# A change to a kernel

A Trainium2 kernel in raw Bass. Each change is traced through the code before it is run; then its result is given, and at the end why.

## The inputs

From the reference program:

~~~python
kernel_name = 'mk_perceiver_d2_seqx_r4_7ed8b7'
~~~

The reference program's inputs, by name, type and shape:

~~~text
x: float32 [16, 64, 256]
ctx_768: float32 [16, 1601, 192]
mask_BxS_bf1: bool [16, 64]
mask_BxS2_bf1: bool [16, 1601]
L0_xattn_Wq: float32 [256, 256]
L0_xattn_bq: float32 [256]
L0_xattn_Wk: float32 [192, 256]
L0_xattn_bk: float32 [256]
L0_xattn_Wv: float32 [192, 256]
L0_xattn_bv: float32 [256]
L0_xattn_Wo: float32 [256, 256]
L0_xattn_bo: float32 [256]
L0_attn_Wh: float32 [256, 256]
L0_attn_bh: float32 [256]
L0_attn_Wq: float32 [256, 256]
L0_attn_bq: float32 [256]
L0_attn_Wk: float32 [256, 256]
L0_attn_bk: float32 [256]
L0_attn_Wv: float32 [256, 256]
L0_attn_bv: float32 [256]
L0_attn_beta: float32 [256]
L0_attn_ln_w: float32 [256]
L0_attn_ln_b: float32 [256]
L0_attn_Wo: float32 [256, 256]
L0_attn_bo: float32 [256]
L0_ffn_gate_w: float32 [16, 256]
L0_ffn_w_gate: float32 [16, 256, 128]
L0_ffn_w_up: float32 [16, 256, 128]
L0_ffn_w_down: float32 [16, 128, 256]
L0_ffn_ws_gate: float32 [256, 128]
L0_ffn_ws_up: float32 [256, 128]
L0_ffn_ws_down: float32 [128, 256]
L1_xattn_Wq: float32 [256, 128]
L1_xattn_Wk: float32 [192, 128]
L1_xattn_Wv: float32 [192, 256]
L1_xattn_W_film_in: float32 [256, 512]
L1_xattn_b_film_in: float32 [512]
L1_xattn_W_film_out: float32 [256, 512]
L1_xattn_b_film_out: float32 [512]
L1_xattn_g_norm_in: float32 [256]
L1_xattn_b_norm_in: float32 [256]
L1_xattn_g_norm_out: float32 [256]
L1_xattn_b_norm_out: float32 [256]
L1_xattn_g_ffn: float32 [256]
L1_xattn_b_ffn: float32 [256]
L1_xattn_W1: float32 [256, 1024]
L1_xattn_b1: float32 [1024]
L1_xattn_W2: float32 [1024, 256]
L1_xattn_b2: float32 [256]
L1_xattn_log_dt: float32 [256]
L1_xattn_A_re: float32 [256, 64]
L1_xattn_A_im: float32 [256, 64]
L1_xattn_C_re: float32 [256, 64]
L1_xattn_C_im: float32 [256, 64]
L1_xattn_D_skip: float32 [256]
L1_xattn_mod_gate: float32 []
L1_attn_q_w: float32 [256, 256]
L1_attn_k_w: float32 [256, 256]
L1_attn_v_w: float32 [256, 256]
L1_attn_w1: float32 [32, 256]
L1_attn_w2: float32 [1024, 32]
L1_attn_conv_w: float32 [1024, 3]
L1_attn_bt_w: float32 [32, 256]
L1_attn_bt_b: float32 [32]
L1_attn_o_w: float32 [256, 512]
L1_attn_omega: float32 [1, 1, 1, 2]
L1_attn_phi: float32 [1, 1, 1, 2]
L1_ffn_gate_w: float32 [256, 8]
L1_ffn_w1: float32 [8, 256, 1024]
L1_ffn_w2: float32 [8, 1024, 256]
~~~

## The kernel

This version passes the check below. Parts that the changes do not touch are left out, as marked.

~~~python
from contextlib import ExitStack
import concourse.bass as bass
from concourse import mybir
ALU = mybir.AluOpType
ACT = mybir.ActivationFunctionType
AX = mybir.AxisListType
F32 = mybir.dt.float32
U32 = mybir.dt.uint32
U8 = mybir.dt.uint8
ds = bass.ds
P = 128
B, T, D = 16, 64, 256
TILES = B * T // P
KD = D // P
C, CH = 192, 96
# ... lines 16 to 21 left out
def width(c):
    return P if c < KC - 1 else KLAST
# ... lines 24 to 85 left out
class LayerNorm:
    def __init__(self, core, stack, name, transposed=True, source=None, affine=None):
        self.core, self.name = core, name
        self.source, self.affine = source or core.x, affine
        nc = core.nc
        sb = lambda n, s: stack.enter_context(nc.sbuf_tensor(f"{name}_ln_{n}", s, F32))
# ... lines 92 to 127 left out
    def scalar(self, act):
# ... lines 129 to 133 left out
        for g in range(TILES // 2):
            act.wait_ge(self.turned, g + 1)
            if self.affine:
                gain, bias, loaded, count = self.affine
                act.wait_ge(loaded, count)
                for k in range(KD):
                    a.activation(self.xnT[:, k, 2 * g * P:(2 * g + 2) * P],
                                 self.core.psum[:, g, k * 2 * P:(k + 1) * 2 * P], ACT.Identity,
                                 bias=bias[:, k:k + 1], scale=gain[:, k:k + 1]).then_inc(self.xnT_ready, 1)
                continue
            a.activation(self.xnT[:, :, 2 * g * P:(2 * g + 2) * P],
                         self.core.psum[:, g, :].rearrange("p (k n) -> p k n", k=KD),
                         ACT.Copy).then_inc(self.xnT_ready, 1)
def start(core):
    nc, x_in = core.nc, core.ins["x"]
    loaded, made = core.sem("start_x_loaded"), core.made
    with nc.Block() as block:
        @block.sync
        def _(sp):
            sp.dma_start(core.x[:], x_in).then_inc(loaded, 16)
            sp.wait_ge(loaded, 16)
        @block.gpsimd
        def _(pool):
            nc.gpsimd.memset(core.ident[:], 0.0).then_inc(made, 1)
            nc.gpsimd.memset(core.ones[:], 1.0).then_inc(made, 1)
            nc.gpsimd.memset(core.zero[:], 0.0).then_inc(made, 1)
            pool.wait_ge(made, 3)
            nc.gpsimd.affine_select(out=core.ident[:], in_=core.ident[:], compare_op=ALU.not_equal, fill=1.0,
                                    base=0, pattern=[[-1, P]], channel_multiplier=1).then_inc(made, 1)
            pool.wait_ge(made, 4)
def finish(core, out):
    nc = core.nc
    stored = core.sem("finish_stored")
    with nc.Block() as block:
        @block.gpsimd
        def _(pool):
            core.zero_last_stage(pool)
        @block.sync
        def _(sp):
            sp.dma_start(out, core.x[:]).then_inc(stored, 16)
            sp.wait_ge(stored, 16)
def cross_attention(core):
    nc, ins, ps, flat = core.nc, core.ins, core.psum, core.flat
    DH, STEPS = 16, 7
    FILL, PV = 6, 7
    KSPLITS = [(0, 401), (401, 802), (802, 1203), (1203, NK)]
    with ExitStack() as stack:
        sb = lambda n, s: stack.enter_context(nc.sbuf_tensor(f"xa_{n}", s, F32))
        sem = lambda n: core.sem(f"xa_{n}")
        ln = LayerNorm(core, stack, "xa")
        wq, wo = sb("wq", [P, KD, D]), sb("wo", [P, 4, D])
        wk, wv = sb("wk", [CH, 2, D]), sb("wv", [CH, 2, D])
        bq, bk, bv = sb("bq", [P, KD]), sb("bk", [P, KD]), sb("bv", [P, 4])
# ... lines 187 to 200 stand in the diff
        q_ps, q_sb, bias_scaled, bo_ps, bo_ready = (sem(n) for n in
            ("q_in_psum", "q_ready", "bq_scaled", "bv_projected", "bo_ready"))
        ctx_loaded = [sem(f"ctx_loaded{i}") for i in range(2)]
        k_ps, k_sb, v_ps, v_sb = sem("k_in_psum"), sem("k_ready"), sem("v_in_psum"), sem("v_ready")
        masks, ones_made, qbd_ready = sem("masks_made"), sem("ones_made"), sem("qbd_ready")
        s_ps, max_step, max_ready = [sem(f"scores_in_psum{u}") for u in range(2)], sem("max_step"), sem("max_ready")
        t_ps, t_sb = sem("max_turned"), sem("shift_ready")
        st_ps, e_done, pv_done = [sem(f"scoresT_in_psum{u}") for u in range(2)], sem("exp_done"), sem("pv_done")
        own_ready, den_ps, den_step, y_ps, x_done = (sem(n) for n in
            ("own_ready", "den_in_psum", "den_step", "y_in_psum", "x_done"))
        QPS = 4
        block = stack.enter_context(nc.Block())
        def tiles(eng):
            yield 0
            with eng.Fori(1, TILES - 1) as i:
                yield i
            yield TILES - 1
        def chunks(d):
            return (2 * d, 2 * d + 1) if d < STEPS - 1 else (KC - 1,)
        QUADS = [("T", 0), ("S", 0), ("T", 1), ("S", 1), ("T", 2), ("S", 2), ("T", 3), ("S", 3), ("S", 4),
                 ("T", 4), ("S", 5), ("S", 6), ("T", 5), ("S", 7), ("T", 6)]
        GROUPS = {d: [] for d in range(STEPS)}
        for q, (kind, n) in enumerate(QUADS):
            if kind == "T":
                step = n
            else:
                GROUPS[step].append(n)
        def units(kind, n, more=True):
            q = QUADS.index((kind, n)) if more else n
            return 2 * q, 2 * q + 1
        def pair(unit):
            return 2 * (unit % 3)
        @block.sync
        def _(sp):
            for dst, name in ((wq, "xa_wq"), (wo, "xa_wo"), (wk, "xa_wk"), (wv, "xa_wv"), (bq, "xa_bq"),
                              (bk, "xa_bk"), (bv, "xa_bv"), (bo, "xa_bo")):
                sp.dma_start(dst[:], ins[name]).then_inc(w_loaded, 16)
            for i in first_then_loop(sp, TILES):
                for h in range(2):
                    if not isinstance(i, int):
                        sp.wait_ge(v_ps, 14 * i + 7 * h - 7)
# ... lines 242 to 253 left out
        def _(pe):
            mmul = nc.tensor.matmul
            ln.tensor(pe)
            pe.wait_ge(w_loaded, 8 * 16)
            for n in range(2):
                pe.wait_ge(ln.xnT_ready, 2 * n + 2)
                for m in range(KD):
                    for k in range(KD):
                        mm = mmul(ps[:, QPS + 2 * n + m, :], wq[:, k, m * P:(m + 1) * P],
                                  ln.xnT[:, k, n * 512:(n + 1) * 512], start=(k == 0), stop=(k == KD - 1))
                    mm.then_inc(q_ps, 1)
            for s in range(4):
                mm = mmul(ps[0:1, 0, 0:D], bv[:, s:s + 1], wo[:, s, :], start=(s == 0), stop=(s == 3))
            mm.then_inc(bo_ps, 1)
            pe.wait_ge(q_sb, 4)
            pe.wait_ge(bo_ready, 1)
            pe.wait_ge(ones_made, 2)
            pe.wait_ge(masks, 5)
            def k_group(tile, h, g, after):
                n, m = g // 2, g % 2
                if g == 0:
                    pe.wait_ge(ctx_loaded[h], 16 * tile + 16)
                pe.wait_ge(*after)
                a, z = KSPLITS[n]
                for k in range(2):
                    mm = mmul(ps[:, FILL, 0:z - a], wk[:, k, m * P:(m + 1) * P], ctxT[:, h, k, a:z],
                              start=(k == 0), stop=(k == 1))
                mm.then_inc(k_ps, 1)
            def v_group(h, g, after):
                pe.wait_ge(*after)
                for c in chunks(g):
                    for k in range(2):
                        mm = mmul(ps[0:width(c), FILL, (c % 2) * D:(c % 2 + 1) * D], ctxT[:, h, k, c * P:c * P + width(c)],
                                  wv[:, k, :], start=(k == 0), stop=(k == 1))
                mm.then_inc(v_ps, 1)
            def scores(h, g, units):
                n, m = g // 2, g % 2
                a, z = KSPLITS[n]
                for u in range(2):
                    for j in (2 * u, 2 * u + 1):
                        rows = slice(32 * j, 32 * j + 32)
                        mmul(ps[:, pair(units[u]) + j % 2, 0:z - a], qbd[rows, h, m].rearrange("p e t -> p (e t)"),
# ... lines 296 to 310 stand in the diff
                cs = chunks(d)
                for c in cs:
                    for m in range(2):
                        for e in range(2):
                            for j in range(4):
                                w, slot = width(c), 2 * m + e
                                at = (2 * (c % 2) + m) * P + e * T
                                mm = mmul(ps[32 * j:32 * j + 32, PV, slot * T:(slot + 1) * T], v1[0:w, c, 8 * m + 2 * j + e, :],
                                          probT[0:w, par, j // 2, j % 2, at:at + T], start=(c == 0 and slot == 0),
                                          stop=(c == KC - 1), skip_group_check=True)
                                if c == cs[-1] and slot == 3:
                                    mm.then_inc(pv_done, 1)
            def turn_max(b):
                pe.wait_ge(max_ready, b + 1)
                nc.tensor.transpose(ps[:, 0, 0:P], nmax[:], core.ident[:]).then_inc(t_ps, 1)
            def denominators(b):
                pe.wait_ge(own_ready, b + 1)
                mmul(ps[:, PV, 4 * T:8 * T], den_of[:].rearrange("p g r -> p (g r)"), own[:], start=True, stop=True
                     ).then_inc(den_ps, 1)
            def project(i, after):
                pe.wait_ge(den_step, 4 * i + 4)
                pe.wait_ge(*after)
                for s in range(4):
                    mmul(ps[:, FILL, 0:D], oT[:, s, :, :].rearrange("p a t -> p (a t)"), wo[:, s, :], start=(s == 0), stop=False)
                mmul(ps[:, FILL, 0:D], core.ones[:], bo[:], start=False, stop=True).then_inc(y_ps, 1)
            def banks_free(kind, n, b, more):
                if not more:
                    pe.wait_ge(e_done, 14 * b + 2 * n - 1)
                    return
                q = QUADS.index((kind, n))
                for back in (1, 2):
                    before = q - back
                    k2, n2 = QUADS[before % len(QUADS)]
                    age = 0 if before >= 0 else 1
                    if k2 == "T":
                        pe.wait_ge(e_done, 14 * (b - age) + 2 * n2 + back)
                    else:
                        pe.wait_ge(max_step, 16 * (b + 1 - age) + 2 * n2 + back)
            pe.wait_ge(qbd_ready, 1)
            for g in range(8):
                if g == 0:
                    k_group(0, 0, 0, (w_loaded, 8 * 16))
                    k_group(0, 0, 1, (k_sb, 1))
                pe.wait_ge(k_sb, g + 1)
                if g:
                    pe.wait_ge(max_step, 2 * g - 1)
                scores(0, g, (2 * g, 2 * g + 1))
                if g < 6:
                    k_group(0, 0, g + 2, (k_sb, g + 2))
                else:
                    v_group(0, g - 6, (k_sb, 8) if g == 6 else (v_sb, 1))
            k_group(0, 1, 0, (v_sb, 2))
            k_group(0, 1, 1, (k_sb, 9))
            v_group(0, 2, (k_sb, 10))
            v_group(0, 3, (v_sb, 3))
            turn_max(0)
            v_group(0, 4, (v_sb, 4))
            for i in range(TILES):
                first, final = isinstance(i, int) and i == 0, isinstance(i, int) and i == TILES - 1
                for h in range(2):
                    b = 2 * i + h
                    before, more, more2 = not (first and h == 0), not (final and h == 1), not final
                    hn, bn = 1 - h, b + 1
                    kb, vb, mb = 8 * b + 8, 7 * b + 7, 16 * b + 16
# ... lines 375 to 381 stand in the diff
                            pe.wait_ge(max_step, 16)
                        scoresT(h, d, units("T", d, more))
                        if d == 0:
                            v_group(h, 5, (x_done, i) if h == 1 and not first else (v_sb, vb - 2))
                        elif d == 1:
                            v_group(h, 6, (k_sb, kb + 3) if more else (v_sb, vb - 1))
                        elif more:
                            last = {2: kb + 4, 3: kb + 5, 4: kb + 7, 5: kb + 9 if more2 else kb + 8, 6: kb + 10}[d]
                            v_group(hn, d - 2, (k_sb, last) if d < 6 or more2 else (v_sb, vb + 4))
                        if more and d == 6:
                            turn_max(bn)
                        if d > 0 or before:
                            if d == 1 and before:
                                pe.wait_ge(den_step, 2 * b - 1)
                            if d == 6:
                                pe.wait_ge(v_sb, vb)
                            pe.wait_ge(e_done, 14 * b + 2 * d)
                            if d == 0 or d == 6 or not more:
                                weigh(d - 1 if d else STEPS - 1, 1 - par)
                        if d == 6 and h == 0 and before:
                            project(i - 1, (v_sb, vb + 5))
                        for g in GROUPS[d] if more else ():
                            if g == 0:
                                pe.wait_ge(qbd_ready, bn + 1)
                            pe.wait_ge(k_sb, kb + g + 1)
                            banks_free("S", g, b, more)
                            scores(hn, g, units("S", g))
                            values_out = {0: vb - 1, 1: vb, 2: vb + 1, 3: vb + 2, 5: vb + 3, 7: vb + 4}
                            after = (v_sb, values_out[g]) if g in values_out else (k_sb, kb + g + 2)
                            if g < 6:
                                k_group(i + h, hn, g + 2, after)
                            elif more2:
                                k_group(i + 1, h, g - 6, after)
                        if more and 0 < d < 6:
                            weigh(d - 1, 1 - par)
                        if d == 0 and before:
                            denominators(b - 1)
            pe.wait_ge(e_done, 14 * B)
            weigh(STEPS - 1, (1 + STEPS - 1) % 2)
            denominators(B - 1)
            project(TILES - 1, (v_sb, 7 * B))
        @block.scalar
        def _(act):
            a_ = nc.scalar
            ln.scalar(act)
            act.wait_ge(bias_scaled, 1)
            for n in range(2):
                for m in range(KD):
                    act.wait_ge(q_ps, 2 * n + m + 1)
                    a_.activation(qT[:, m, n * 512:(n + 1) * 512], ps[:, QPS + 2 * n + m, :], ACT.Identity,
                                  bias=bq[:, m:m + 1], scale=DH ** -0.5).then_inc(q_sb, 1)
            def keys(g_count, h, g):
                n, m = g // 2, g % 2
                act.wait_ge(k_ps, g_count)
                a, z = KSPLITS[n]
                a_.activation(kT[:, h, m, a:z], ps[:, FILL, 0:z - a], ACT.Identity, bias=bk[:, m:m + 1]).then_inc(k_sb, 1)
            def exponentials(b, d, par, units, h):
                w, n = (P, 512) if d < STEPS - 1 else (KLAST, 256)
                for u in range(2):
                    act.wait_ge(st_ps[u], 2 * (STEPS * b + d + 1))
                    at = pair(units[u])
                    a_.activation(probT[0:w, par, u, :, 0:n], ps[0:w, at:at + 2, 0:n], ACT.Exp,
# ... lines 444 to 450 stand in the diff
            for g in range(8):
                keys(g + 1, 0, g)
            for g in range(2):
                keys(g + 9, 1, g)
            shifts(0, 0)
            for i in tiles(act):
                first, final = isinstance(i, int) and i == 0, isinstance(i, int) and i == TILES - 1
                for h in range(2):
                    b = 2 * i + h
                    before, more, more2 = not (first and h == 0), not (final and h == 1), not final
                    hn, kb = 1 - h, 8 * b + 8
                    for d in range(STEPS):
                        par = (h + d) % 2
                        if d >= 2 or before:
                            act.wait_ge(pv_done, 4 * (STEPS * b + d - 1))
                        exponentials(b, d, par, units("T", d, more), h)
                        if d == 0 and before:
                            if not (first and h == 1):
                                act.wait_ge(den_step, 2 * b - 2)
                            outputs(b - 1)
                        for g in GROUPS[d] if more else ():
                            if g < 6:
                                keys(kb + g + 3, hn, g + 2)
                            elif more2:
                                keys(kb + g + 3, h, g - 6)
                        if more and d == 6:
                            shifts(b + 1, hn)
            act.wait_ge(den_step, 2 * B - 2)
            outputs(B - 1)
        @block.vector
        def _(dve):
            v = nc.vector
            ln.vector(dve)
            dve.wait_ge(w_loaded, 8 * 16)
            v.tensor_scalar(bq[:], bq[:], DH ** -0.5, None, ALU.mult).then_inc(bias_scaled, 1)
            halves = core.ident[:].rearrange("p (a b c) -> p b a c", b=2, c=16)
            v.reduce_sum(pair_mask[:, 0:1], halves[:, 0], AX.XY).then_inc(masks, 1)
            v.reduce_sum(pair_mask[:, 1:2], halves[:, 1], AX.XY).then_inc(masks, 1)
            strips = core.ident[:].rearrange("p (g r) -> p r g", r=32)
# ... lines 490 to 497 stand in the diff
            def spread(b, h):
                q = qT[:, :, ds(b * T, T)].unsqueeze(2).broadcast_to([P, 2, 2, T])
                v.tensor_tensor(qbd[:, h], q, pair_mask[:].unsqueeze(1).unsqueeze(3).broadcast_to([P, 2, 2, T]),
                                ALU.mult).then_inc(qbd_ready, 1)
            def maximum(b, g, units):
                n, m = g // 2, g % 2
                a, z = KSPLITS[n]
                for u in range(2):
                    dve.wait_ge(s_ps[u], 2 * (8 * b + 2 * n + m + 1))
                    at = pair(units[u])
                    v.tensor_reduce(part_max[:, n, m, 2 * u:2 * u + 2], ps[:, at:at + 2, 0:z - a], AX.X, ALU.max,
                                    negate=True).then_inc(max_step, 1)
            def combine(b):
                dve.wait_ge(max_step, 16 * b + 16)
                v.tensor_reduce(nmax[:].rearrange("p (j r) -> p r j", r=32)[:, 0:2, :],
                                part_max[:].rearrange("p n m j -> p m j n"), AX.X, ALU.min).then_inc(max_ready, 1)
            def values(count, g):
                dve.wait_ge(v_ps, count)
                if g < 6:
                    v.tensor_copy(v1[:, 2 * g:2 * g + 2, :, 0:16],
                                  ps[:, FILL, :].rearrange("p (c h d) -> p c h d", c=2, h=16)).then_inc(v_sb, 1)
                else:
                    v.tensor_copy(v1[0:KLAST, KC - 1, :, 0:16],
                                  ps[0:KLAST, FILL, 0:D].rearrange("p (h d) -> p h d", h=16)).then_inc(v_sb, 1)
            def divide(b, h):
                dve.wait_ge(den_ps, b + 1)
                v.reciprocal(rden[:], ps[:, PV, 4 * T:8 * T]).then_inc(den_step, 1)
                dve.wait_ge(den_step, 2 * b + 1)
                v.tensor_tensor(oT[:, :, h, :], own[:].rearrange("p (s t) -> p s t", s=4),
                                rden[:].rearrange("p (s t) -> p s t", s=4), ALU.mult).then_inc(den_step, 1)
            def add(i):
                dve.wait_ge(y_ps, i + 1)
                xt = core.x[:, ds(i, 1), :].rearrange("p a n -> p (a n)")
                v.tensor_tensor(xt, ps[:, FILL, 0:D], xt, ALU.add).then_inc(x_done, 1)
            spread(0, 0)
            for g in range(8):
                maximum(0, g, (2 * g, 2 * g + 1))
                if g == 7:
                    values(1, 0)
            dve.wait_ge(ones_made, 2)
            combine(0)
            for g in range(1, 5):
                values(g + 1, g)
            for i in tiles(dve):
                first, final = isinstance(i, int) and i == 0, isinstance(i, int) and i == TILES - 1
                for h in range(2):
# ... lines 544 to 549 left out
                    for d in range(STEPS):
# ... lines 551 to 554 left out
                        for g in GROUPS[d] if more else ():
                            maximum(bn, g, units("S", g))
# ... lines 557 to 565 left out
def linear_attention(core):
    nc, ins, ps = core.nc, core.ins, core.psum
    PAIRS = TILES // 2
    with ExitStack() as stack:
        sb = lambda n, s: stack.enter_context(nc.sbuf_tensor(f"la_{n}", s, F32))
# ... lines 571 to 596 left out
        def _(sp):
# ... lines 598 to 600 left out
            sp.dma_start(gain[:], ins["la_gain"].broadcast_to([P, D])).then_inc(w_loaded, 16)
            sp.dma_start(bias[:], ins["la_bias"].broadcast_to([P, D])).then_inc(w_loaded, 16)
# ... lines 603 to 612 left out
        def _(pe):
# ... lines 614 to 631 left out
            for i in first_then_loop(pe, PAIRS):
# ... lines 633 to 656 left out
                for u in range(2):
                    pe.wait_ge(k_sb, 2 * i + u + 1)
                    pe.wait_ge(v_sb, 2 * i + u + 1)
                    for b in range(2):
                        rows = slice(T * b, T * b + T)
# ... lines 662 to 677 left out
        def _(act):
# ... lines 679 to 681 left out
            def turn(i):
                act.wait_ge(turned, i + 1)
                nc.scalar.activation(gT[:].rearrange("p a b c -> p (a b c)"), ps[:, 5, :], ACT.Copy).then_inc(gT_ready, 1)
            for i in first_then_loop(act, PAIRS):
# ... lines 686 to 689 left out
                for u in range(2):
                    act.wait_ge(kv_ps, 2 * i + u + 1)
                    nc.scalar.activation(k[:, u, :], ps[:, 1 + 2 * u, 0:D], ACT.Sigmoid, bias=core.zero[:]).then_inc(k_sb, 1)
                    nc.scalar.activation(v1[:, u, :, 0, :], ps[:, 1 + 2 * u, D:2 * D].rearrange("p (a b) -> p a b", a=KD),
                                         ACT.Copy).then_inc(v_sb, 1)
# ... lines 695 to 700 left out
        def _(dve):
# ... lines 702 to 705 left out
            mask = blocks[:].unsqueeze(1).unsqueeze(3).broadcast_to([P, 4, P // 16, 16])
# ... lines 707 to 710 left out
            for i in first_then_loop(dve, PAIRS):
# ... lines 712 to 737 left out
                wide = lambda r: r[:].unsqueeze(1).broadcast_to([P, 2, D])
# ... lines 739 to 748 left out
def experts_top2(core):
    nc, ins, ps = core.nc, core.ins, core.psum
    E, M, SCALE = 16, 128, 2.5
    with ExitStack() as stack:
        sb = lambda n, s, t=F32: stack.enter_context(nc.sbuf_tensor(f"m2_{n}", s, t))
# ... lines 754 to 759 left out
        top, at = sb("top", [P, TILES, 8]), sb("at", [P, TILES, 8], U32)
# ... lines 761 to 845 left out
        def _(dve):
# ... lines 847 to 860 left out
            c.link(v.scalar_tensor_tensor(weight[:], top[:, :, 0:2], SCALE, tsum[:].unsqueeze(2).broadcast_to([P, TILES, 2]),
# ... lines 862 to 884 left out
class Filter:
# ... lines 886 to 892 left out
        self.core = core
# ... lines 894 to 978 left out
    def powers(self, core, stack, pool):
        nc, N, L = core.nc, self.N, self.L
        sb = lambda n, s: stack.enter_context(nc.sbuf_tensor(f"powers_{n}", s, F32))
# ... lines 982 to 986 left out
        for k in range(KD):
# ... lines 988 to 991 left out
            while s < L:
                wide = lambda z: z.unsqueeze(1).broadcast_to([P, s, N])
# ... lines 994 to 1013 left out
def topk_attention(core, xn, cT, ln):
    nc, ins, ps, flat = core.nc, core.ins, core.psum, core.flat
    H, DH, PAIRS, TOP = 4, 32, 2, 32
    MASKED, TAKEN = 1e30, -3e38
    with ExitStack() as stack:
        sb = lambda n, s, t=F32: stack.enter_context(nc.sbuf_tensor(f"tk_{n}", s, t))
# ... lines 1020 to 1027 left out
        row, mask8 = slice(CH, CH + 1), sb("mask8", [CH + 1, 2, NK], U8)
# ... lines 1029 to 1032 left out
        nmax, total, scale = sb("nmax", [P, 2]), sb("total", [P, 2]), sb("scale", [P, 2])
# ... lines 1034 to 1037 left out
        cs = sb("cs", [P, C])
# ... lines 1039 to 1044 left out
        t_ps, t_sb, c_ps, cs_ready, f_ps, f_sb = sem("attn_turned"), sem("attnT_ready"), sem("c_in_psum"), sem("c_scaled"), sem("c_folded"), sem("folded_ready")
# ... lines 1046 to 1049 left out
        LATE, EARLY = slice(KLO, NK), slice(0, KLO)
# ... lines 1051 to 1088 left out
        def _(pool):
# ... lines 1090 to 1100 left out
            def attention(i, u):
# ... lines 1102 to 1108 left out
                one = slice(u % 2, u % 2 + 1)
# ... lines 1110 to 1113 left out
                nc.gpsimd.tensor_tensor(scale[:, one], tmt[:, u // 2:u // 2 + 1], total[:, one],
# ... lines 1115 to 1126 left out
        def _(pe):
# ... lines 1128 to 1158 left out
            def weigh(i, u):
# ... lines 1160 to 1163 left out
                for a, chunks in enumerate((late, early)):
                    pe.wait_ge(a_ready, 2 * n + a + 1)
                    for c in chunks:
                        mm = nc.tensor.transpose(flat[0:width(c), TCOL + c * P:TCOL + (c + 1) * P],
                                                 e_all[:, c * P:c * P + width(c)], core.ident[:])
                    mm.then_inc(t_ps, 1)
                pe.wait_ge(ctx_loaded[h], 16 * i + 16)
                for c in late + early:
                    if c in (KC - 1, 0):
                        pe.wait_ge(t_sb, 3 * n + (2 if c else 3))
                    mm = nc.tensor.matmul(flat[:, CCOL:CCOL + C], aT[0:width(c), c, :], ctx[0:width(c), h, c, :],
# ... lines 1175 to 1177 left out
                for c in range(2):
                    mm = nc.tensor.matmul(ps[0:CH, 4, c * T:(c + 1) * T], cs[:, c * CH:(c + 1) * CH], fold[:],
# ... lines 1180 to 1189 left out
        def _(act):
            ln.scalar(act)
            for n in range(2):
                act.wait_ge(q_ps, n + 1)
                nc.scalar.activation(qT[:, n * 512:(n + 1) * 512], ps[:, 4 + n, :], ACT.Copy,
                                     scale=DH ** -0.5).then_inc(q_sb, 1)
            g = 0
            for n in range(2):
                for h in range(H):
                    for c in range(2):
                        act.wait_ge(qw_ps, g + 1)
                        nc.scalar.activation(qw[:, c, h, n * 512:(n + 1) * 512], ps[0:CH, g % 4, :], ACT.Copy).then_inc(qw_sb, 1)
                        g += 1
            def bring(i, u):
# ... lines 1204 to 1207 left out
                nc.scalar.activation(s[:, u % 2, :], flat[:, 0:NK], ACT.Copy).then_inc(s_sb, 1)
            def exps(i, u):
                n, one = 4 * i + u, slice(u % 2, u % 2 + 1)
# ... lines 1211 to 1219 left out
            def rest(i, u):
                n = 4 * i + u
                act.wait_ge(t_ps, 2 * n + 1)
                nc.scalar.activation(aT[0:KLAST, KC - 1, :], ps[0:KLAST, 7, 0:P], ACT.Copy).then_inc(t_sb, 1)
                nc.scalar.activation(aT[:, 8:12, :].rearrange("p a b -> p (a b)"), ps[:, 6, :], ACT.Copy).then_inc(t_sb, 1)
                act.wait_ge(t_ps, 2 * n + 2)
                nc.scalar.activation(aT[:, 0:8, :].rearrange("p a b -> p (a b)"), flat[:, TCOL:TCOL + 8 * P],
                                     ACT.Copy).then_inc(t_sb, 1)
                act.wait_ge(c_ps, n + 1)
                act.wait_ge(scale_ready, n + 1)
                nc.scalar.activation(cs[:], flat[:, CCOL:CCOL + C], ACT.Copy, scale=scale[:, u % 2:u % 2 + 1]).then_inc(cs_ready, 1)
                act.wait_ge(f_ps, n + 1)
                nc.scalar.activation(part[:, u % 2, :, ds((2 * i + u // 2) * T, T)],
                                     ps[0:CH, 4, 0:2 * T].rearrange("p (c t) -> p c t", c=2), ACT.Copy).then_inc(f_sb, 1)
            for i in first_then_loop(act, TILES):
                for u in range(4):
                    if u % 2 == 0:
                        h = u // 2
                        act.wait_ge(ctxT_loaded[h], 32 * i + 32)
                        nc.scalar.activation(ctxT[row, h, 0, :], mask8[row, h, :], ACT.Copy, scale=MASKED, bias=-MASKED
# ... lines 1240 to 1247 left out
        def _(dve):
# ... lines 1249 to 1252 left out
            nc.vector.tensor_tensor(wkh[:], wkT[:].unsqueeze(1).broadcast_to([P, H, C]),
                                    head_mask[:].unsqueeze(2).broadcast_to([P, H, C]), ALU.mult).then_inc(wkh_ready, 1)
# ... lines 1255 to 1271 left out
def filtered_ffn(core, xn, cT, kernel):
    nc, ins, ps = core.nc, core.ins, core.psum
    HID = 1024
    NT = TILES * P
    with ExitStack() as stack:
        sb = lambda n, s: stack.enter_context(nc.sbuf_tensor(f"ff_{n}", s, F32))
# ... lines 1278 to 1291 left out
        with ExitStack() as inner:
# ... lines 1293 to 1299 left out
            def _(sp):
                for dst, n in ((params, "params"), (gate, None), (wv, "wv"), (wf, "film"), (film_bias, "film_bias"),
                               (w1, "w1"), (w2, "w2"), (b1, "b1"), (b2, "b2")):
                    src = ins["ff_" + n] if n else ins["ff_gate"].broadcast_to([P, 1])
                    sp.dma_start(dst[:], src).then_inc(w_loaded, 16)
                sp.dma_start(gain[:], ins["ff_gain"].broadcast_to([P, D])).then_inc(w_loaded, 16)
                sp.dma_start(bias[:], ins["ff_bias"].broadcast_to([P, D])).then_inc(w_loaded, 16)
# ... lines 1307 to 1314 left out
            def _(pe):
# ... lines 1316 to 1334 left out
                for k in range(KD):
                    pe.wait_ge(step, z_step(k))
                    for m, l in enumerate(by_pe):
                        pe.wait_ge(taps_ready, KD * m + k + 1)
                        for n in range(2):
                            half = slice(n * 512, (n + 1) * 512)
# ... lines 1341 to 1346 left out
            def _(act):
                ln.scalar(act)
                for n in range(2):
                    for m in range(KD):
                        act.wait_ge(ct_ps, 2 * n + m + 1)
                        nc.scalar.activation(ct[:, m, n * 512:(n + 1) * 512], ps[:, 4 + 2 * n + m, :],
                                             ACT.Copy).then_inc(ct_sb, 1)
                act.wait_ge(bias_ready, 2)
                g = 0
                for j in range(8):
                    for n in range(2):
                        act.wait_ge(film_ps, g + 1)
                        nc.scalar.activation(film[:, j // 2, j % 2, n * 512:(n + 1) * 512], ps[:, 4 + g % 4, :],
                                             ACT.Identity, bias=film_bias[:, j:j + 1], scale=gate[:]).then_inc(film_sb, 1)
# ... lines 1361 to 1454 left out
        with ExitStack() as inner:
# ... lines 1456 to 1461 left out
            def _(dve):
                ln.vector(dve)
                c = Chain(affine, dve)
                wide = lambda a: a[:].unsqueeze(1).broadcast_to([P, TILES, D])
# ... lines 1466 to 1476 left out
def path_attention(core):
    nc, ins, ps, flat = core.nc, core.ins, core.psum, core.flat
    G, NT = 4, TILES * P
    LEVELS = (2, 4, 8, 16, 32)
    with ExitStack() as stack:
        sb = lambda n, s: stack.enter_context(nc.sbuf_tensor(f"pa_{n}", s, F32))
# ... lines 1483 to 1495 left out
        masks, chained = sem("masks"), sem("mask_step")
        with ExitStack() as inner:
# ... lines 1498 to 1526 left out
            def _(pool):
# ... lines 1528 to 1537 left out
                for h in range(2):
                    rows = slice(T * h, T * h + T)
# ... lines 1540 to 1554 left out
                for compact, full in compacts:
                    for h in range(2):
                        rows = slice(T * h, T * h + T)
# ... lines 1558 to 1563 left out
                for n in range(4):
                    c.step(g.tensor_copy(spread_heads[:, n, :].rearrange("p (h c) -> p h c", c=16),
                                         core.ident[:, 32 * n:32 * n + 8].unsqueeze(2).broadcast_to([P, 8, 16])))
                g.memset(same[:], 0.0).then_inc(masks, 1)
                by = lambda a: a.rearrange("p (b t) -> p b t", b=B)
                for n in range(G):
                    pool.wait_ge(s_done, n + 1)
                    g.tensor_tensor(by(ab[:, n, 1, :]), by(ab[:, n, 1, :]),
                                    core.filter.rotary[:, 1, :].unsqueeze(1).broadcast_to([P, B, T]), ALU.mult
                                    ).then_inc(turned, 1)
            @block.tensor
            def _(pe):
# ... lines 1576 to 1597 left out
                def norms(g):
                    pe.wait_ge(masks, 1)
# ... lines 1600 to 1612 left out
                def low_products(g, a):
                    if g:
                        pe.wait_ge(c_done, 2 * (g - 1) + a + 1)
                    for q in (2 * a, 2 * a + 1):
                        rows = slice(32 * q, 32 * q + 32)
# ... lines 1618 to 1660 left out
            def _(act):
                ln.scalar(act)
                for n in range(2):
                    act.wait_ge(l_ps, n + 1)
                    nc.scalar.activation(w32[:, n * 512:(n + 1) * 512], ps[:, 4 + n, :], ACT.Copy).then_inc(l_sb, 1)
# ... lines 1666 to 1676 left out
                def low_out(g, a):
                    for q in (2 * a, 2 * a + 1):
                        act.wait_ge(r_ps, 4 * g + q + 1)
                        half = slice((q % 2) * 512, (q % 2 + 1) * 512)
                        nc.scalar.activation(ab[:, g, q // 2, half], ps[:, q, :], ACT.Copy,
                                             scale=conv[:, q // 2, g, 2:3]).then_inc(r_sb, 1)
                def slabs_out(count):
                    nonlocal out
                    for out in range(out, out + count):
# ... lines 1686 to 1691 left out
                        else:
                            nc.scalar.activation(o, ps[:, 6 + n, :], ACT.Copy).then_inc(p_sb, 1)
# ... lines 1694 to 1728 left out
                for n in range(4):
                    act.wait_ge(v_ps, n + 1)
                    nc.scalar.activation(v2[:, 4 * n:4 * n + 4, :].rearrange("p b c -> p (b c)"), ps[:, n, :],
                                         ACT.Copy)
                slabs_out(4)
            @block.vector
            def _(dve):
# ... lines 1736 to 1743 left out
                wide = lambda a: a.unsqueeze(1).broadcast_to([P, B, T])
# ... lines 1745 to 1793 left out
        S, AHEAD, CH = 16, 5, 2
# ... lines 1795 to 1824 left out
        log_ps, log_sb, soft_step, shifted, e_done, normed = (sem(n) for n in
            ("logits_in_psum", "logits_ready", "softmax_step", "shifted", "exp_done", "normed"))
        pt_ps, pt_sb, ot_ps, ot_sb, y_ps, y_done = (sem(n) for n in
            ("prob_turned", "probT_ready", "o_turned", "oT_ready", "y_in_psum", "y_done"))
        half = (slice(0, T), slice(T, P))
# ... lines 1830 to 1839 left out
        with ExitStack() as inner:
            block = inner.enter_context(nc.Block())
            four = lambda m: m.unsqueeze(1).broadcast_to([P, 4, m.shape[-1]])
            cols_of = lambda b: slice(b * T, (b + 1) * T)
            flatter = lambda m: m.rearrange("p j c -> p (j c)")
            in_bank = lambda bank, lo, hi: ps[:, bank, lo:hi].rearrange("p (j c) -> p j c", j=4)
            def term_operands(c, i):
                m = blk[:, c % 2, :, 0:i, i].unsqueeze(2).broadcast_to([P, CH, i, i])
# ... lines 1848 to 1852 left out
            def _(sp):
                def store_m(b):
                    sp.wait_ge(mt_sb, G * (b + 1))
                    for h in range(8):
                        rows, cols = slice(S * h, S * h + S), slice(S * (h % 4), S * (h % 4) + S)
# ... lines 1858 to 1875 left out
                def load_inverses(b, kinds=((inv, 0, inv_dram), (invT, T, invT_dram))):
# ... lines 1877 to 1880 left out
                    for h in range(8):
                        rows, cols = slice(S * h, S * h + S), slice(S * (h % 4), S * (h % 4) + S)
# ... lines 1883 to 1905 left out
            def _(pool):
                g_ = nc.gpsimd
                def spread(dst, src, odd_first=0):
                    parity = head_parity[:, odd_first:odd_first + 2]
                    return g_.tensor_tensor(dst, src.unsqueeze(2).broadcast_to([P, G, 2, T]),
                                            parity.unsqueeze(1).unsqueeze(3).broadcast_to([P, G, 2, T]), ALU.mult)
# ... lines 1912 to 1923 left out
                def level(b, n):
# ... lines 1925 to 1931 left out
                    g_.tensor_tensor(apart(of(cTs[n][:])), apart(of(mts[:, b % AHEAD])),
                                     part(level_c[:, n, :], s, 1).unsqueeze(1).broadcast_to([P, 4 * G, rows, s]), ALU.mult
                                     ).then_inc(level_ready[n], 1)
                def mask_right(b):
                    pool.wait_ge(rhs_raw, G * (b + 1))
                    r = rhs[:].rearrange("p g j c -> p (g j) c")
                    g_.tensor_tensor(r, r, below[:].unsqueeze(1).broadcast_to([P, 4 * G, T]), ALU.mult).then_inc(rhs_sb, 1)
                def spread_v(b):
                    if b:
                        pool.wait_ge(ot_ps, b)
                    g_.tensor_tensor(vt[:], v2[:, b, :].rearrange("p (h c) -> p h c", c=16
                                                                  ).unsqueeze(2).broadcast_to([P, 8, 2, 16]),
                                     half_mask[:].unsqueeze(1).unsqueeze(3).broadcast_to([P, 8, 2, 16]), ALU.mult
# ... lines 1945 to 1984 left out
            def _(pe):
                mmul = nc.tensor.matmul
                def strips(at, col, left, right, b, done):
                    for g in range(G):
                        for j in range(4):
                            rows = slice(32 * j, 32 * j + 32)
                            mm = mmul(ps[:, at + j, col + g * T:col + (g + 1) * T], left[rows, g].rearrange("p a t -> p (a t)"),
# ... lines 1992 to 2000 left out
                def raw_logits(b):
                    pe.wait_ge(q_spread, b + 1)
                    for c in range(G):
                        for s in range(4):
                            rows = slice(32 * s, 32 * s + 32)
                            mmul(ps[:, XB(b) + s, c * T:(c + 1) * T], qt[rows, c].rearrange("p a t -> p (a t)"),
                                 k[rows, c, cols_of(b)], start=(c == 0), stop=False, skip_group_check=True)
                def right_sides(b, at):
                    pe.wait_ge(wb_spread, b + 1)
                    for g in range(G):
                        for j in range(4):
                            rows = slice(32 * j, 32 * j + 32)
                            mm = mmul(ps[:, at + j, g * T:(g + 1) * T], wbt[rows, g].rearrange("p a t -> p (a t)"),
# ... lines 2014 to 2016 left out
                def product(bank, col, left, right, crossed, **kw):
                    kw = kw or dict(start=True, stop=True)
                    for j in range(4):
                        for a in range(2):
                            r = right[half[a], j, :]
                            n = r.shape[-1]
                            mm = mmul(ps[half[a ^ crossed], bank, col + n * j:col + n * (j + 1)], left[half[a], j, :], r, **kw)
# ... lines 2024 to 2049 left out
                def logits(b, g):
                    pe.wait_ge(sol_sb, G * b + g + 1)
                    product(XB(b) + g, 0, qw[:, b % 2, g], sol[:, g], 0, start=False, stop=True, skip_group_check=True
# ... lines 2053 to 2060 left out
                def weigh(b, at):
                    pe.wait_ge(pt_sb, 2 * b + 2)
                    pe.wait_ge(vt_ready, b + 1)
                    for c in range(8):
                        rows = slice(32 * (c % 4), 32 * (c % 4) + 32)
                        mm = mmul(ps[rows, at + 2, (c // 4) * P:(c // 4 + 1) * P], vt[:, c].rearrange("p e c -> p (e c)"),
# ... lines 2067 to 2101 left out
                def project(t):
# ... lines 2103 to 2108 left out
                    for c in range(KD):
                        for r in range(2):
                            mm = mmul(ps[:, y_bank[t], 0:D], oT[:, c, r, t * P:(t + 1) * P],
# ... lines 2112 to 2138 left out
            def _(act):
                a = nc.scalar
                def exponentials(b):
                    act.wait_ge(shifted, b + 1)
                    a.activation(prob[:, b % 2], prob[:, b % 2], ACT.Exp, bias=core.zero[:]).then_inc(e_done, 1)
                def probs_turned(b, at):
                    for c in range(2):
# ... lines 2146 to 2148 left out
                        a.activation(flatter(probT[:, 4 * c:4 * c + 4, :]), ps[:, at + c, :], ACT.Copy).then_inc(pt_sb, 1)
                def out_turned(b, at):
                    act.wait_ge(ot_ps, b + 1)
                    for c in range(KD):
                        a.activation(oT[:, c, :, cols_of(b)],
                                     ps[:, at + 2, c * P:(c + 1) * P].rearrange("p (r i) -> p r i", r=2),
                                     ACT.Copy).then_inc(ot_sb, 1)
                def right_out(b, at):
                    for g in range(G):
                        act.wait_ge(k_ps, G * b + g + 1)
                        a.activation(flatter(rhs[:, g]), ps[:, at + g, 0:4 * T], ACT.Copy).then_inc(rhs_raw, 1)
                def turn_inverses(c):
# ... lines 2161 to 2163 left out
                    a.activation(blk_invT[:, c % 2], blk_inv[:, c % 2].rearrange("p b i j -> p b j i"), ACT.Copy
                                 ).then_inc(v_turned, 1)
                act.wait_ge(mt_sb, G * 2)
                for h in range(8):
                    rows, cols = slice(S * h, S * h + S), slice(S * (h % 4), S * (h % 4) + S)
# ... lines 2169 to 2174 left out
                for h in range(8):
                    rows, cols = slice(S * h, S * h + S), slice(S * (h % 4), S * (h % 4) + S)
# ... lines 2177 to 2179 left out
                for b in range(B):
                    for g in range(G):
                        act.wait_ge(x_ps, G * b + g + 1)
                        a.activation(flatter(x[:, g]), ps[:, XB(b) + g, 4 * T:8 * T], ACT.Copy).then_inc(x_sb, 1)
                    if b >= 2:
                        probs_turned(b - 2, XB(b))
                    for g in range(G):
                        act.wait_ge(first_ps, G * b + g + 1)
                        a.activation(flatter(sol[:, g]), ps[:, YB(b) + g, 0:4 * T], ACT.Copy).then_inc(first_sb, 1)
                    if b >= 2:
                        out_turned(b - 2, XB(b))
                    for g in range(G):
                        act.wait_ge(z_ps, G * b + g + 1)
                        a.activation(flatter(z[:, g]), ps[:, YB(b) + g, 4 * T:6 * T], ACT.Copy).then_inc(z_sb, 1)
# ... lines 2194 to 2206 left out
            def _(dve):
# ... lines 2208 to 2230 left out
                def shift(b):
                    dve.wait_ge(soft_step, 3 * b + 1)
                    v.tensor_tensor(prob[:, b % 2], prob[:, b % 2], mx[:].unsqueeze(2).broadcast_to([P, 16, T]),
                                    ALU.subtract).then_inc(shifted, 1)
# ... lines 2235 to 2239 left out
                def normalise(b):
                    dve.wait_ge(soft_step, 3 * b + 3)
                    v.tensor_tensor(prob[:, b % 2], prob[:, b % 2], den[:].unsqueeze(2).broadcast_to([P, 16, T]),
# ... lines 2243 to 2274 left out
                for b in range(B):
# ... lines 2276 to 2282 left out
                    if b:
                        maxima(b - 1)
                        shift(b - 1)
# ... lines 2286 to 2308 left out
                shift(B - 1)
# ... lines 2310 to 2315 left out
def expert_choice(core):
    nc, ins, ps = core.nc, core.ins, core.psum
# ... lines 2318 to 2320 left out
    with ExitStack() as stack:
        sb = lambda n, s, t=F32: stack.enter_context(nc.sbuf_tensor(f"ec_{n}", s, t))
# ... lines 2323 to 2339 left out
        made, g_ps, step, shifted, e_done, p_ready = (sem(n) for n in ("made", "scores_in_psum", "step", "shifted", "exp_done", "p_ready"))
# ... lines 2341 to 2357 left out
        def _(pool):
# ... lines 2359 to 2362 left out
            for t in range(TILES):
                pool.wait_ge(xin_ps, t + 1)
                nc.gpsimd.tensor_tensor(hot[:, t], hot[:, t], p[:, t, :].unsqueeze(2).broadcast_to([P, E, P]),
                                        ALU.mult).then_inc(weighted, 1)
        @block.tensor
        def _(pe):
            mmul = nc.tensor.matmul
# ... lines 2370 to 2372 left out
            for t in range(TILES):
                for k in range(KD):
                    mm = mmul(ps[:, 4, t * E:(t + 1) * E], ln.xnT[:, k, t * P:(t + 1) * P], wg[:, k, :],
# ... lines 2376 to 2385 left out
            for t in range(TILES):
# ... lines 2387 to 2390 left out
                for k in range(KD):
                    mm = mmul(ps[:, t % 4, k * E * PER:(k + 1) * E * PER], ln.xn[:, t, k * P:(k + 1) * P],
# ... lines 2393 to 2395 left out
            for i in first_then_loop(pe, E // 2):
                for s in range(2):
                    e = 2 * i + s
                    pe.wait_ge(e_loaded[s], 32 * i + 32)
                    for j in range(J):
                        if j % 2 == 0:
                            pe.wait_ge(h_sb, 4 * e)
                        for k in range(KD):
                            mm = mmul(ps[:, j // 2, (j % 2) * SLOTS:(j % 2 + 1) * SLOTS], w1[:, s, k, j * P:(j + 1) * P],
# ... lines 2405 to 2407 left out
                    for m in range(2):
                        pe.wait_ge(y_sb, 2 * e)
                        for j in range(J):
                            if m == 0 and j % 2 == 0:
                                pe.wait_ge(h_sb, 4 * e + j // 2 + 1)
                            mm = mmul(ps[:, 4 + m, 0:D], hid[:, j, m * P:(m + 1) * P], w2[:, s, j, :],
# ... lines 2414 to 2418 left out
            for t in range(TILES):
# ... lines 2420 to 2428 left out
                for e in range(E):
                    if e % 4 == 0:
                        pe.wait_ge(ht_sb, 2 * t + e // 4 + 1)
                    mm = mmul(ps[:, 4 + t % 4, 0:D], hotT[:, t % 2, e, :], y[:, e, t // 4, :], start=(e == 0), stop=(e == E - 1))
                mm.then_inc(out_ps, 1)
        @block.scalar
        def _(act):
            ln.scalar(act)
            act.wait_ge(shifted, 1)
            nc.scalar.activation(p[:], p[:], ACT.Exp, bias=core.zero[:]).then_inc(e_done, 1)
            act.wait_ge(pt_ps, 1)
            for n in range(2):
                nc.scalar.activation(pT[:, n * 512:(n + 1) * 512], ps[0:E, 5 + n, :], ACT.Copy).then_inc(pt_sb, 1)
            for t in range(TILES):
                act.wait_ge(xin_ps, t + 1)
                nc.scalar.activation(xin[:, :, :, t * PER:(t + 1) * PER],
                                     ps[:, t % 4, :].rearrange("p (k e n) -> p k e n", k=KD, e=E), ACT.Copy).then_inc(xin_sb, 1)
# ... lines 2446 to 2451 left out
            for t in range(TILES):
                for n in range(2):
# ... lines 2454 to 2456 left out
                    nc.scalar.activation(hotT[:, t % 2, 4 * n:4 * n + 4, :].rearrange("p e n -> p (e n)"),
                                         ps[:, 2 * (t % 2) + n, :], ACT.Copy).then_inc(ht_sb, 1)
        @block.vector
        def _(dve):
            ln.vector(dve)
            v, c = nc.vector, Chain(step, dve)
            by_expert = lambda a: a.unsqueeze(2).broadcast_to([P, TILES, E])
# ... lines 2464 to 2466 left out
            v.tensor_tensor(p[:], logits, by_expert(red[:]), ALU.subtract).then_inc(shifted, 1)
# ... lines 2468 to 2486 left out
            for t in range(TILES):
                v.tensor_tensor(hot[:, t], slot[:, t, :].unsqueeze(2).broadcast_to([P, E, P]),
                                number[:, t // 4, :].unsqueeze(1).broadcast_to([P, E, P]), ALU.is_equal).then_inc(hot_ready, 1)
# ... lines 2490 to 2498 left out
        core = Core(nc, ctx, ins)
        start(core)
        core.filter = None
# ... lines 2502 to 2607 left out
~~~

## The check

Each version is built for the chip and then run in the instruction-level simulator with its race detector on. The run must end, and the outputs must be finite and agree with the reference within bounds. A version can fail by a data race, a semaphore race, a deadlock, NaN or inf, wrong values, a read of memory that it has not written, or a refusal by the build. The simulator fills memory that was never written with NaN and refuses most reads of bytes that still belong to an earlier tile. The race detector takes semaphore waits and drains, with what follows from them, as order. Queue order serves between TensorE's matmuls and transposes, except in the row-tile case below; on another engine it does not order a compute instruction's write after an earlier compute instruction's read, whatever the distance. It also counts as data races, when nothing orders them, two engines on one PSUM bank and 32-partition quadrant, reads included; two matmuls from different row tiles of one tiling mode into one bank and quadrant; and two Pool instructions in which different Q7 cores both read or both write the same 16 partitions, the cores being counted from each operand's start partition. A wait on an engine's compute instruction covers its earlier compute instructions. Most reads of SBUF or PSUM bytes last written under another tensor's name are refused, padding included.

## Change 1, to the kernel above

~~~diff
--- before.py
+++ after.py
@@ -187,14 +187,14 @@
         bo = sb("bo", [1, D])
         qT = sb("qT", [P, KD, TILES * P])
         pair_mask, row_mask = sb("pair_mask", [P, 2]), sb("row_mask", [P, 2])
-        shift_of, den_of = sb("shift_of", [P, 2, P]), sb("den_of", [P, 4, 32])
+        ones_of, den_of = sb("ones_of", [P, P]), sb("den_of", [P, 4, 32])
         qbd = sb("qbd", [P, 2, 2, 2, T])
         ctxT = sb("ctxT", [CH, 2, 2, NK])
         kT = sb("kT", [P, 2, 2, NK])
         v1 = sb("v1", [P, KC, 16, 32])
         probT = sb("probT", [P, 2, 2, 2, 512])
         part_max, nmax = sb("part_max", [P, 4, 2, 4]), sb("nmax", [P, P])
-        shift = sb("shift", [P, 2, P])
+        shift = sb("shift", [P, 2, 2, P])
         own, rden = sb("own", [P, 4 * T]), sb("rden", [P, 4 * T])
         oT = sb("oT", [P, 4, 2, T])
         w_loaded = sem("weights_loaded")
@@ -296,15 +296,25 @@
                              kT[rows, h, m, a:z], start=True, stop=True).then_inc(s_ps[u], 1)
             def scoresT(h, d, units):
                 cs = chunks(d)
+                w, n = width(cs[0]), len(cs)
+                def shifted(j, start):
+                    rows = slice(32 * j, 32 * j + 32)
+                    o = ps[0:w, pair(units[j // 2]) + j % 2, 0:2 * n * P]
+                    return mmul(o, ones_of[rows, 0:w],
+                                shift[rows, h].rearrange("p m t -> p (m t)").unsqueeze(1).broadcast_to([32, n, 2 * P]),
+                                start=start, stop=False, skip_group_check=True)
+                def raw(c, m, j, start):
+                    rows = slice(32 * j, 32 * j + 32)
+                    at = (2 * (c % 2) + m) * P
+                    return mmul(ps[0:w, pair(units[j // 2]) + j % 2, at:at + P], kT[rows, h, m, c * P:c * P + w],
+                                qbd[rows, h, m].rearrange("p e t -> p (e t)"), start=start, stop=True,
+                                skip_group_check=True)
+                for j in range(4):
+                    shifted(j, True)
                 for c in cs:
                     for m in range(2):
                         for j in range(4):
-                            rows, w = slice(32 * j, 32 * j + 32), width(c)
-                            at = (2 * (c % 2) + m) * P
-                            o = ps[0:w, pair(units[j // 2]) + j % 2, at:at + P]
-                            mmul(o, kT[rows, h, m, c * P:c * P + w], qbd[rows, h, m].rearrange("p e t -> p (e t)"),
-                                 start=True, stop=False)
-                            mm = mmul(o, shift_of[rows, m, 0:w], shift[rows, h, :], start=False, stop=True)
+                            mm = raw(c, m, j, False)
                             if c == cs[-1] and m == 1:
                                 mm.then_inc(st_ps[j // 2], 1)
             def weigh(d, par):
@@ -375,7 +385,7 @@
                     for d in range(STEPS):
                         par = (h + d) % 2
                         if d == 0:
-                            pe.wait_ge(t_sb, b + 1)
+                            pe.wait_ge(t_sb, 2 * b + 2)
                         if before or d:
                             banks_free("T", d, b, more)
                         else:
@@ -444,7 +454,8 @@
                                   bias=core.zero[0:w, :]).then_inc(e_done, 1)
             def shifts(b, h):
                 act.wait_ge(t_ps, b + 1)
-                a_.activation(shift[:, h, :], ps[:, 0, 0:P], ACT.Copy).then_inc(t_sb, 1)
+                for m in range(2):
+                    a_.activation(shift[:, h, m, :], ps[:, 0, 0:P], ACT.Copy, scale=row_mask[:, m:m + 1]).then_inc(t_sb, 1)
             def outputs(b):
                 act.wait_ge(pv_done, 28 * b + 28)
                 a_.activation(own[:], ps[:, PV, 0:4 * T], ACT.Copy).then_inc(own_ready, 1)
@@ -490,8 +501,7 @@
             v.reduce_sum(row_mask[:], strips[:, 0:2, :], AX.X).then_inc(masks, 1)
             v.tensor_copy(den_of[:], core.ident[:].rearrange("p (g r) -> p g r", r=32)[:, :, 16:17].broadcast_to([P, 4, 32])
                           ).then_inc(masks, 1)
-            dve.wait_ge(masks, 4)
-            v.tensor_copy(shift_of[:], row_mask[:].unsqueeze(2).broadcast_to([P, 2, P])).then_inc(masks, 1)
+            v.memset(ones_of[:], 1.0).then_inc(masks, 1)
             dve.wait_ge(bo_ps, 1)
             v.tensor_tensor(bo[:], ps[0:1, 0, 0:D], bo[:], ALU.add).then_inc(bo_ready, 1)
             dve.wait_ge(q_sb, 4)
~~~

### Trace

1. Hunks in order.
 - Buffers: `shift_of` [P,2,P] becomes `ones_of` [P,P], and `shift` grows to [P,2,2,P].
 - `scoresT`: the shift is now one wide matmul per row strip j with `start=True`. The raw products follow with `start=False`. Banks are `pair(units[j//2]) + j%2`, semaphores `st_ps[0..1]`.
 - PE at d == 0: the wait on `t_sb` goes from b+1 to 2b+2.
 - ACT `shifts`: two activations, each with scale `row_mask[:, m:m+1]` and each incrementing `t_sb`.
 - DVE set-up: `dve.wait_ge(masks, 4)` and the `shift_of` copy go. A `memset` of `ones_of` takes over the fifth `masks` increment.

2. Space. `shift_of` took 1024 bytes per partition and `ones_of` takes 512. `shift` goes from 1024 to 2048. The net growth is 512 bytes. The full total cannot be formed from the printed lines, and the growth is small.

3. Value of the shift term. Previously the sum over r in strip j was row_mask[r,m] * turned[r,t]. Now the scale puts row_mask[r,m] * turned[r,t] into `shift[r,h,m,t]`, and a stationary of ones sums it. The sums are the same. Column order: `at = (2*(c%2)+m)*P`. The moving operand repeats (m t), 256 columns, n times, so c%2 = 0 gets columns 0..255 and c%2 = 1 gets 256..511. For d = 6, c = 12 is even and n = 1, giving columns 0..255, which matches the ACT read of 256.

4. Shapes. Output is [w, 512] and moving is [32, 2, 256]. Both have 512 elements per partition, one 2 KiB bank exactly. At d = 6 it is [KLAST, 256] against [32, 1, 256]. The zero step is a read only. The output is two-dimensional and the moving operand three-dimensional; the Trainium skill does not say whether a builder compares those shapes, and nothing printed refuses it.

5. Do the accumulation bits survive? For T0, units are (0, 1) and the banks are 0,1 for j = 0,1 and 2,3 for j = 2,3. For T1, q = 2, units (4, 5) give pairs 2 and 4, so banks 2,3,4,5. For T6, q = 14, units (28, 29) again give 2 and 4. Each j has a bank of its own, so no second `start=True` falls in it before the raw products. As the Trainium skill's PSUM page says, the first flag clears the bank over the written quadrants and the matmul then sets its columns; the following `start=False` products therefore add. Here w is the same for shift and raw within one call, so the quadrants agree.

6. Could two row tiles meet in one bank? Strip j writes only its own bank in both `shifted` and `raw`, so the four loops never share one. Earlier users of the banks are covered by `banks_free` before `scoresT` starts, and the new wide matmuls sit inside `scoresT`, after it. The increments still come from the last raw product of each j, two per u. ACT's target 2*(7b+d+1) still matches.

7. `t_sb` counts. `shifts(0, 0)` gives 2, and PE waits for 2 at b = 0. `shifts(b+1, hn)` brings it to 2(b+1)+2, the wait at the next b. At b = 15 the wait is 32, with 16 calls of two increments. The wait also covers both ACT reads of bank 0 before T0 writes it.

8. Overwrite of `shift[:, hn]` at d = 6 of b. Its last readers are the `scoresT` calls of b-1. ACT has waited for every `st_ps` of b-1 in `exponentials`, and each covers the shift matmul of its row tiles. That closes it.

9. New ACT read of `row_mask`. It is DVE's third `masks` instruction. ACT waits on `t_ps`, which comes from `turn_max`, and PE passed `pe.wait_ge(masks, 5)` long before. `ones_of` is the fifth increment (2 pair_mask, 1 row_mask, 1 den_of, 1 memset), so the same wait covers the PE reads. A [P,1] fp32 scale on a Copy is already used for `cs`.

10. What else did the removed `dve.wait_ge(masks, 4)` order? It made DVE wait for its own writes of `pair_mask` (increments 1 and 2), `row_mask` and `den_of`. The copy out of `row_mask` is gone. But `spread(0, 0)` reads `pair_mask[:]` on DVE as an input of `tensor_tensor`. Is there another wait between the two `reduce_sum` writes and this read?
 - `dve.wait_ge(bo_ps, 1)`: PE raises it after the q products and four bv products, before its own `masks` wait. PE's prior waits in the printed lines are `w_loaded` and `xnT_ready`. None follows from `masks`.
 - `dve.wait_ge(q_sb, 4)`: ACT needs `bias_scaled` and `q_ps`. `bias_scaled` is incremented by the `bq` multiply, which stands in front of the reductions, so it does not cover them.
 - The line after that is the definition of `spread`, then the others, then the call `spread(0, 0)`. No wait lies between.

11. Does queue order on DVE cover this read after write? Between them stand the `row_mask` reduction, the `den_of` copy, the memset and the `bo` add. The Trainium skill's VectorE page says the drain does not make a same-engine read after write safe, and reports that one intervening DVE op removed the stale read in its measurement. So stale values are unlikely here. The check, however, takes waits and drains as order and grants queue order to TensorE only. By that rule the write of `pair_mask` and its read in `spread(0, 0)` are unordered on every schedule. Whether its detector lets distance serve for this direction is not stated; only a write after a read is named as never covered.

12. Later `spread` calls are after PE waits on `masks` 5 that flow back through `s_ps`, so only the first call is exposed.

13. Weighing. The wide shift matmul, the bank use, the counts and the new `row_mask` read all close. The remaining fault is the lost order between the `pair_mask` reductions and the first `spread`, met in set-up before any scores. The forecast is a data race on `pair_mask`, with the four intervening DVE instructions as the main reason it might be let through.

Verdict before the run: it fails with a data race (chance of passing: 36 in 100).

### Result

The version failed with a data race.

~~~text
RaceCondition: Single-core race (core 0)
READ(xa_pair_mask) without proper synchronization with prior op WRITE(xa_pair_mask) which is DVE instruction #66, but this READ is only synchronized with DVE instructions through #65.
Prior Instruction I-8871 : DVE TensorReduce out=[dt.float32@xa_pair_mask_set:[[2, 128], [1, 1]]] in=[dt.float32@ident_set:[[128, 128], [32, 4], [1, 16]]] op=AluOpType.add axis=AxisListType.XY  update:S[xa_masks_made]++1
Current Instruction I-8879 : DVE TensorTensor wait:S[xa_q_ready]>=4 out=[dt.float32@xa_qbd_set:[[512, 128], [1, 256]]] in=[dt.float32@xa_qT_set:[[2048, 128], [1024, 2], [0, 2], [1, 64]], dt.float32@xa_pair_mask_set:[[2, 128], [0, 2], [1, 2], [0, 64]]] op=AluOpType.mult  update:S[xa_qbd_ready]++1
~~~

## Trying a fix

Step 10 found this fault: the message's READ of `xa_pair_mask` is the first `spread`, waiting only for `S[xa_q_ready]>=4`, covered through DVE #65; the WRITE is #66, a `reduce_sum`. Removing `dve.wait_ge(masks, 4)` set it off. A DVE wait covering both reductions must return.

~~~diff
--- before.py
+++ after.py
@@ -503,4 +503,5 @@
                           ).then_inc(masks, 1)
             v.memset(ones_of[:], 1.0).then_inc(masks, 1)
+            dve.wait_ge(masks, 5)
             dve.wait_ge(bo_ps, 1)
             v.tensor_tensor(bo[:], ps[0:1, 0, 0:D], bo[:], ALU.add).then_inc(bo_ready, 1)
~~~

The wait stands after all five increments of `masks` and before `spread(0, 0)`, so both reductions are ordered before the read. Five is the full total that PE already awaits; no increment is left uncounted, and all five stand earlier on DVE, so it cannot deadlock. What remains is a second fault hidden by the early stop: the scores were never reached, and the wide shift matmul, `t_sb` counts and bank order rest on the trace. Chance of passing: 88 in 100.

The patched version passed the check.

The run confirms that the restored wait ends the race and that the change then passes, wide shift matmul and counts included; the patched version was not run on a chip. The patch restores the order that the check found missing. A count of 2 would cover `pair_mask`; 5 also makes DVE await three later set-up writes, once, before the `bo` add. No part of the change is given up, and the printed lines show no second place to mend.

## Why change 1 failed

Before the change, `dve.wait_ge(masks, 4)` stood for the `shift_of` copy but also protected the first `spread`. The check's rule decides: waits and drains order accesses, and DVE queue order did not serve.

On a chip, the Trainium skill's VectorE page reports that one intervening DVE op removed the stale read. At least four stand here, so by that measurement only the checker objects.

The trace in hindsight. The forecast was right. Step 10 decided it, by following `bo_ps` and `q_sb` back and finding that `bias_scaled` precedes the reductions.

Step 6 is false in "covered by `banks_free` before `scoresT` starts": the first call, b = 0 and d = 0, takes the other branch, `pe.wait_ge(max_step, 16)`, which 8 groups of 2 increments meet.

Step 13's "four intervening DVE instructions" holds for the second reduction; from the first there are five: the second reduction, `row_mask`, `den_of`, the memset and the `bo` add.

Step 11 left open whether distance serves for a read after a write; the result settles that it did not here. Step 12 rests on later `spread` calls in left-out lines, and step 10 did not see the body of `ln.tensor`. The patched version's pass agrees with step 13 that the bank use and the counts close.

To carry over. When a change removes a semaphore wait, list every earlier access that the wait covered, and check that each later conflicting access that relied on it, on the same engine or on one ordered through it, is still ordered by another wait, by a drain, or by queue order where that serves.
